# A change to a kernel

A Trainium2 kernel in Tile for eight cores. Each change is traced through the code before it is run; then its result is given, and at the end why.

## The inputs

From the reference program:

~~~python
kernel_name = 'mk_adj_preln_d2_adj_64_8a1050'
~~~

The reference program's inputs, by name, type and shape, before any split over the cores:

~~~text
x: bfloat16 [4096, 64]
adj: bfloat16 [4096, 4096]
L0_gnn_weight: bfloat16 [64, 64]
L0_gnn_bias: bfloat16 [64]
L1_gnn_weight: bfloat16 [64, 64]
L1_gnn_bias: bfloat16 [64]
~~~

## The kernel

This version passes the check below.

~~~python
import numpy as np
import ml_dtypes
from contextlib import ExitStack
from concourse import mybir
import concourse.bass as bass
F32 = mybir.dt.float32
BF = mybir.dt.bfloat16
F32R = mybir.dt.float32r
I16 = mybir.dt.int16
AF = mybir.ActivationFunctionType
ALU = mybir.AluOpType
AX = mybir.AxisListType
N = 4096
NB = 32
OWN = 4
C = 64
KF = 70
KU = 66
LN_EPS = 1e-5
CREG = 2.0 ** -10
BIG = 1e10
VMAX = float(2.0 * np.arctanh(np.float64(np.float32(1.0 - 1e-5))))
TINY = 6e-8
GRP = [list(range(8))]
QOFF = {3: 0, 2: 4096, 1: 7168, 0: 9216}
NF = 10240
SLOTS = [(3, 4, 4), (3, 0, 4), (2, 4, 4), (2, 0, 4), (1, 0, 8), (0, 0, 8)]
def input_shard_spec():
    eight = ("core_a", "core_b", "hbm")
    return {"adj": (eight, None), "x": (eight, None)}
def _consts():
    ident = np.eye(128, dtype=np.float32)
    tri = 12800.0 * ident - 128.0 * np.tril(np.ones((128, 128), np.float32), -1)
    cw = np.zeros((128, 32), np.float32)
    for b in range(NB):
        for k in range(16):
            cw[k, b] = -128.0 if 2 * k > b else 0.0
            cw[32 + k, b] = -128.0 if 2 * k + 1 > b else 0.0
    sel = np.zeros((128, 2), np.float32)
    sel[64, 0] = sel[96, 0] = 1.0
    sel[64:66, 1] = 1.0
    a = np.concatenate([ident, tri, cw, sel], axis=1)
    return a.astype(ml_dtypes.bfloat16)
class _Pinned:
    def __init__(self, tc, eng):
        self._tc, self._eng = tc, eng
    def __getattr__(self, name):
        f = getattr(self._eng, name)
        def call(*a, **k):
            return self._tc.keep_in_program_order(f(*a, **k))
        return call
def kernel(tc, ins, outs):
    nc = tc.nc
    out = outs[0]
    x, adj = ins["x"], ins["adj"]
    cst = _consts()
    cdram = nc.inline_tensor(cst, name="cst")
    V, S, P, T = (_Pinned(tc, e) for e in (nc.vector, nc.scalar, nc.gpsimd, nc.tensor))
    with ExitStack() as es:
        pool = es.enter_context(tc.sbuf_pool(name="main", bufs=1))
        sm = es.enter_context(tc.sbuf_pool(name="small", bufs=1))
        wk = es.enter_context(tc.sbuf_pool(name="work", bufs=3))
        psE = es.enter_context(tc.psum_pool(name="psE", bufs=2))
        psC = es.enter_context(tc.psum_pool(name="psC", bufs=2))
        psA = es.enter_context(tc.psum_pool(name="psA", bufs=1))
        xo = pool.tile([128, OWN, C], BF, name="xo")
        nc.sync.dma_start(out=xo[:], in_=x[:, :].rearrange("(k p) c -> p k c", p=128))
        aT = pool.tile([128, NB, 512], BF, name="aT")
        def load_at(c):
            nc.sync.dma_start_transpose(out=aT[:, c * 8:(c + 1) * 8, :], in_=adj[:, c * 1024:(c + 1) * 1024])
        load_at(3)
        cb = pool.tile([128, cst.shape[1]], BF, name="cb")
        nc.scalar.dma_start(out=cb[:], in_=cdram[:, :])
        S.preload_act_table_set("abs_reciprocal_sqrt_and_small")
        w0b = pool.tile([128, C], BF, name="w0b")
        w1b = pool.tile([128, C], BF, name="w1b")
        for q in range(2):
            nc.sync.dma_start(out=w0b[64 * q:64 * q + 64, :], in_=ins["L0_gnn_weight"][:, :])
            nc.sync.dma_start(out=w1b[64 * q:64 * q + 64, :], in_=ins["L1_gnn_weight"][:, :])
        bb = pool.tile([128, 2, C], BF, name="bb")
        nc.sync.dma_start(out=bb[:, 0, :], in_=ins["L0_gnn_bias"][:].unsqueeze(0).to_broadcast([128, C]))
        nc.sync.dma_start(out=bb[:, 1, :], in_=ins["L1_gnn_bias"][:].unsqueeze(0).to_broadcast([128, C]))
        ident, tri = cb[:, 0:128], cb[:, 128:256]
        cw, sel = cb[:, 256:288], cb[:, 288:290]
        epst = pool.tile([128, 1], F32, name="epst")
        P.memset(epst[:], LN_EPS)
        XN = pool.tile([128, OWN, KF], F32, name="XN")
        YN = pool.tile([128, OWN, KF], F32, name="YN")
        P.memset(XN[:, :, 67:68], 1.0)
        P.memset(YN[:, :, 67:68], 0.5)
        zk = pool.tile([128, KU], BF, name="zk")
        P.memset(zk[:], 0.0)
        ones32 = pool.tile([128, 32], BF, name="ones32")
        P.memset(ones32[:], 1.0)
        ind = pool.tile([128, 16, 32], BF, name="ind")
        P.memset(ind[:], 0.0)
        P.memset(ind[:].rearrange("p k r -> p (k r)")[:, 0:512:33], 1.0)
        m2 = pool.tile([128, 2], F32R, name="m2")
        P.memset(m2[:].bitcast(F32), -2.0)
        identf = pool.tile([128, 128], F32, name="identf")
        P.tensor_copy(identf[:], ident)
        tdbs = pool.tile([128, 4, 512], BF, name="tdbs")
        P.memset(tdbs[64:128, :, :], 0.0)
        XF = pool.tile([128, 512], F32R, name="XF")
        YF = pool.tile([128, 2, 8, 256], F32R, name="YF")
        XA = pool.tile([128, 512], F32R, name="XA")
        P.memset(XA[64:128, :].bitcast(F32), 0.0)
        P.memset(XF[64:128, :].bitcast(F32), 0.0)
        V.memset(YF[64:128, 0, :, :].bitcast(F32), 0.0)
        P.memset(YF[64:128, 1, :, :].bitcast(F32), 0.0)
        R = pool.tile([128, NF], BF, name="R")
        RA = pool.tile([128, NF], BF, name="RA")
        SS = pool.tile([128, NF], BF, name="SS")
        mw = pool.tile([128, NB, 512], BF, name="mw")
        td = psA.tile([128, 512], F32, name="td")
        dgt = psA.tile([128, 512], F32, name="ag")
        tds = pool.tile([128, 512], F32, name="tds")
        def stats(Xc, nb, tg):
            st = sm.tile([128, nb, 6], F32, name="st" + tg)
            mv = sm.tile([128, nb, 2], F32, name="mv" + tg)
            for k in range(nb):
                V.bn_stats(st[:, k, :], Xc[:, k, :])
            for k in range(nb):
                V.bn_aggr(mv[:, k, :], st[:, k, :])
            return mv
        def mask(c):
            V.tensor_scalar(out=mw[:, c * 8:(c + 1) * 8, :], in0=aT[:, c * 8:(c + 1) * 8, :], scalar1=0.0, scalar2=None, op0=ALU.not_equal)
        def totals(c):
            if c < 3:
                T.matmul(td[0:32, :], ident[:, 0:32], tdbs[:, c + 1, :], start=True, stop=False, tile_position=(0, 0))
                T.matmul(td[32:64, :], ident[:, 32:64], tdbs[:, c + 1, :], start=True, stop=False, tile_position=(0, 32))
            for k in range(4 * c, 4 * c + 4):
                f, l = k == 12, k == 4 * c + 3
                T.matmul(td[0:32, :], ind[:, k, :], mw[:, 2 * k, :], start=f, stop=l, tile_position=(0, 0))
                T.matmul(td[32:64, :], ind[:, k, :], mw[:, 2 * k + 1, :], start=f, stop=l, tile_position=(0, 32))
                l = k == 3
                T.matmul(dgt[64:96, :], ones32[:], aT[:, 2 * k, :], start=f, stop=l, tile_position=(0, 64))
                T.matmul(dgt[96:128, :], ones32[:], aT[:, 2 * k + 1, :], start=f, stop=l, tile_position=(0, 96))
        cts = {}
        def relu_mm(b):
            cts[b] = psC.tile([128, 512], F32, name="ct")
            T.matmul(cts[b][:], tri, mw[:, b, :], start=True, stop=False)
            T.matmul(cts[b][:], cw[:, b:b + 1].to_broadcast([128, 128]), tdbs[:, b // 8, :], start=False, stop=True)
        def relu(b, eng):
            o = mw[:, b, :].bitcast(I16)
            if eng is S:
                S.activation(o, cts[b][:], AF.Relu)
            else:
                V.tensor_scalar(out=o, in0=cts[b][:], scalar1=0.0, scalar2=None, op0=ALU.max)
        mv = stats(xo, OWN, "o")
        ro = sm.tile([128, OWN], F32, name="ro")
        S.activation(ro[:], mv[:, :, 1], AF.Abs_reciprocal_sqrt, bias=epst[:])
        zo = sm.tile([128, OWN, C], F32, name="zo")
        ho = pool.tile([128, OWN, C], BF, name="ho")
        sq = sm.tile([128, OWN, C], F32, name="sq")
        x2o = pool.tile([128, OWN], F32, name="x2o")
        for k in range(OWN):
            V.tensor_scalar(out=zo[:, k, :], in0=xo[:, k, :], scalar1=mv[:, k, 0:1], scalar2=ro[:, k:k + 1],
                            op0=ALU.subtract, op1=ALU.mult)
        for k in range(OWN):
            V.tensor_scalar(out=ho[:, k, :], in0=zo[:, k, :], scalar1=0.0, scalar2=None, op0=ALU.max)
            if k % 2 == 0:
                S.activation(sq[:, k, :], ho[:, k, :], AF.Square, accum_out=x2o[:, k:k + 1])
        for k in (1, 3):
            V.scalar_tensor_tensor(out=sq[:, k, :], in0=ho[:, k, :], scalar=1.0, in1=ho[:, k, :], op0=ALU.mult, op1=ALU.mult,
                                   accum_out=x2o[:, k:k + 1])
        omx = pool.tile([128, OWN], F32, name="omx")
        V.tensor_scalar(out=omx[:], in0=x2o[:], scalar1=-1.0, scalar2=1.0, op0=ALU.mult, op1=ALU.add)
        ax = sm.tile([128, OWN], F32, name="ax")
        V.tensor_scalar(out=ax[:], in0=x2o[:], scalar1=1.0 + CREG, scalar2=1e-9, op0=ALU.mult, op1=ALU.add)
        dd = sm.tile([128, OWN], F32, name="dd")
        V.tensor_scalar(out=dd[:], in0=omx[:], scalar1=0.0, scalar2=TINY, op0=ALU.is_equal, op1=ALU.mult)
        V.tensor_tensor(out=dd[:], in0=dd[:], in1=omx[:], op=ALU.add)
        alo = pool.tile([128, OWN], F32, name="alo")
        V.reciprocal(out=alo[:], in_=dd[:])
        V.tensor_scalar(out=YN[:, :, 68], in0=dd[:], scalar1=0.0, scalar2=None, op0=ALU.is_gt)
        V.tensor_scalar(out=YN[:, :, 69], in0=dd[:], scalar1=0.0, scalar2=None, op0=ALU.is_lt)
        V.tensor_tensor(out=YN[:, :, 0:64], in0=ho[:], in1=alo[:].unsqueeze(2).to_broadcast([128, OWN, C]), op=ALU.mult)
        V.tensor_copy(YN[:, :, 64:66], alo[:].unsqueeze(2).to_broadcast([128, OWN, 2]))
        V.tensor_tensor(out=YN[:, :, 66], in0=alo[:], in1=x2o[:], op=ALU.mult)
        V.tensor_scalar(out=XN[:, :, 0:64], in0=YN[:, :, 0:64], scalar1=-2.0, scalar2=None, op0=ALU.mult)
        V.tensor_tensor(out=ax[:], in0=ax[:], in1=alo[:], op=ALU.mult)
        V.tensor_scalar(out=XN[:, :, 66], in0=alo[:], scalar1=1.0 + CREG, scalar2=None, op0=ALU.mult)
        axh = sm.tile([128, OWN], BF, name="axh")
        V.tensor_copy(axh[:], ax[:])
        V.tensor_scalar(out=XN[:, :, 68], in0=YN[:, :, 69], scalar1=BIG, scalar2=None, op0=ALU.mult)
        V.tensor_scalar(out=XN[:, :, 69], in0=YN[:, :, 68], scalar1=BIG, scalar2=None, op0=ALU.mult)
        V.tensor_copy(XN[:, :, 64], axh[:])
        V.tensor_tensor(out=XN[:, :, 65], in0=ax[:], in1=axh[:], op=ALU.subtract)
        yown = pool.tile([KF, 512], F32R, name="yown")
        yps = psE.tile([128, 2, 512], F32, name="e")
        for q in (1, 0):
            for k in (2 * q, 2 * q + 1):
                T.transpose(yps[0:KF, q, (k % 2) * 128:(k % 2 + 1) * 128], YN[:, k, :], identf[:])
            S.activation(yown[:, 256 * q:256 * q + 256], yps[0:KF, q, 0:256], AF.Copy)
        P.tensor_copy(YF[0:1, 0, 0, 0:1], aT[0:1, 31, 0:1])
        xps = psE.tile([128, 2, 512], F32, name="e")
        for k in range(OWN):
            T.transpose(xps[0:KF, 0, k * 128:(k + 1) * 128], XN[:, k, :], identf[:])
        S.activation(XA[0:68, :], xps[0:68, 0, :], AF.Copy)
        S.activation(XF[0:KF, :], xps[0:KF, 0, :], AF.Copy)
        aab = pool.tile([128, OWN], F32, name="aab")
        V.scalar_tensor_tensor(out=aab[:], in0=alo[:], scalar=-1.0, in1=alo[:], op0=ALU.mult, op1=ALU.max)
        Hown = pool.tile([128, OWN, KU], BF, name="Hown")
        HB = pool.tile([128, 8 * OWN * KU + 32], BF, name="HB")
        P.memset(HB[:, 8 * OWN * KU:], 0.0)
        HBv = HB[:, 0:8 * OWN * KU].rearrange("p (r f) -> p r f", r=8)
        ub = sm.tile([128, OWN], F32, name="ub")
        V.scalar_tensor_tensor(out=ub[:], in0=x2o[:], scalar=1.0, in1=aab[:], op0=ALU.add, op1=ALU.mult)
        V.tensor_tensor(out=Hown[:, :, 0:64], in0=ho[:], in1=aab[:].unsqueeze(2).to_broadcast([128, OWN, C]), op=ALU.mult)
        V.tensor_copy(Hown[:, :, 64], ub[:])
        V.tensor_tensor(out=Hown[:, :, 65], in0=ub[:], in1=Hown[:, :, 64], op=ALU.subtract)
        with tc.collective(replica_groups=GRP, shared_outs=[YF[:]], sems=2) as cc:
            for q in (1, 0):
                cc.remote_dma_broadcast_einops(YF[0:KF, q, :, :], yown[:, 256 * q:256 * q + 256], remote_sem=cc.sems[q], repeat="R p f -> S p R f")
            for q in (1, 0):
                cc.wait_inc(cc.sems[q], 16, acquire=[YF[0:KF, q, :, :]])
        hops = psC.tile([128, 512], F32, name="ct")
        for k in range(OWN):
            for q in range(2):
                T.matmul(hops[64 * q:64 * q + 64, k * 128:(k + 1) * 128], ho[:, k, :], ident, start=True, stop=True, tile_position=(0, 64 * q))
        hoT = pool.tile([128, 512], BF, name="hoT")
        V.tensor_copy(hoT[:], hops[:])
        hwps = psC.tile([128, OWN, C], F32, name="ct")
        for k in range(OWN):
            T.matmul(hwps[:, k, :], hoT[0:64, k * 128:(k + 1) * 128], w0b[0:64, :], start=True, stop=True)
        hW = pool.tile([128, OWN, C], F32, name="hW")
        V.tensor_copy(hW[:], hwps[:])
        mask(3)
        P.tensor_tensor(out=yown[0:1, 0:512:256], in0=YF[0:1, 0, 7, 0:1].to_broadcast([1, 2]), in1=YF[0:1, 1, 7, 0:1].to_broadcast([1, 2]), op=ALU.add)
        P.tensor_copy(aT[0:1, 0:24:8, 0], yown[0:1, 0:1].to_broadcast([1, 3]))
        load_at(2)
        load_at(1)
        load_at(0)
        w0f = pool.tile([128, C], F32R, name="w0f")
        P.tensor_copy(w0f[:], w0b[:])
        w1f = pool.tile([128, C], F32R, name="w1f")
        P.tensor_scalar(out=w1f[:], in0=w1b[:], scalar1=2.0 ** 27, scalar2=None, op0=ALU.mult)
        selt = pool.tile([128, 1], F32, name="selt")
        P.tensor_copy(selt[:], sel[:, 0:1])
        selr = pool.tile([128, 2], F32R, name="selr")
        P.tensor_copy(selr[:], sel[:, 1:2].to_broadcast([128, 2]))
        identr = pool.tile([128, 128], F32R, name="identr")
        P.tensor_copy(identr[:], ident)
        aTq = aT[:].rearrange("p (r b) i -> p r b i", b=4)
        pq = {}
        qq = {}
        es_ = {}
        class Slot:
            def __init__(self, i):
                self.b, self.r0, self.nr = SLOTS[i]
                self.W = 128 * (self.b + 1)
                self.off = QOFF[self.b] + self.r0 * self.W
                self.width = self.nr * self.W
                self.per_bank = 512 // self.W
                self.tw = min(self.width, 2 * self.per_bank * self.W)
                self.nt = self.width // self.tw
            def of(self, t):
                return t[:, self.off:self.off + self.width]
            def part(self, t, j, base=None):
                o = self.off if base is None else base
                v = t[:, o + j * self.tw:o + (j + 1) * self.tw]
                return v.rearrange("p (k f) -> p k f", k=2)
            def rv(self, ap):
                return ap.rearrange("p (r f) -> p r f", f=self.W)
        SL = [Slot(i) for i in range(6)]
        def emm(i, j, mv, add):
            sl = SL[i]
            e = psE.tile([128, 2, 512], F32, name="e")
            es_[i, j] = e[:, :, 0:sl.per_bank * sl.W]
            sp = sl.part(SS, j)
            for bank in range(2):
                for m in range(sl.per_bank):
                    r = sl.r0 + (2 * j + bank) * sl.per_bank + m
                    o = e[:, bank, m * sl.W:(m + 1) * sl.W]
                    w = YF[:, sl.b // 2, r, (sl.b % 2) * 128:(sl.b % 2 + 1) * 128]
                    T.matmul(o, w, mv[:, 0:sl.W], start=True, stop=not add)
                    if add:
                        T.matmul(o, ident, sp[:, bank, m * sl.W:(m + 1) * sl.W], start=False, stop=True)
        def square(i, j):
            pq[i, j] = wk.tile([128, 2, 512], F32, name="pq", tag="pv")
            S.activation(pq[i, j][:, :, 0:SL[i].tw // 2], es_[i, j], AF.Square)
        def qop(i, j):
            if j == 0:
                qq[i] = wk.tile([128, 2048], BF, name="q", bufs=4)
            V.tensor_scalar(out=SL[i].part(qq[i], j, 0), in0=pq[i, j][:, :, 0:SL[i].tw // 2], scalar1=0.25, scalar2=1e-8,
                            op0=ALU.subtract, op1=ALU.max)
        def rop(i):
            S.activation(SL[i].of(R), qq[i][:, 0:SL[i].width], AF.Abs_reciprocal_sqrt)
        def sop(i, eng):
            eng.tensor_tensor(out=SL[i].of(SS), in0=qq[i][:, 0:SL[i].width], in1=SL[i].of(R), op=ALU.mult)
        def ra(i, eng):
            sl = SL[i]
            eng.tensor_tensor(out=sl.rv(sl.of(RA)), in0=sl.rv(sl.of(R)), in1=aTq[:, sl.r0:sl.r0 + sl.nr, sl.b, 0:sl.W], op=ALU.mult)
        side = {0: (3, [], [("t", 3)], []),
                1: (None, [31], [30, 29], [28]),
                2: (None, [27], [26, ("m", 2)], [25]),
                3: (2, [24], [("t", 2), ("m", 1)], []),
                4: (1, [23], [22, ("t", 1), 21], [20]),
                5: (0, [("m", 0)], [19, ("T", 0)], [18])}
        pool_s = (0, 1)
        ra_at = {0: (0,), 2: (1,), 3: (2,), 4: (3,), 5: (4, 5)}
        def do(items, eng):
            for it in items:
                if it[0] == "m":
                    mask(it[1])
                elif it[0] == "t":
                    V.tensor_copy(tdbs[0:64, it[1], :], td[0:64, :])
                else:
                    S.activation(tdbs[0:64, it[1], :], td[0:64, :], AF.Copy)
        order = [(i, j) for i in range(6) for j in range(SL[i].nt)]
        emm(0, 0, XA, False)
        emm(0, 1, XA, False)
        square(0, 0)
        square(0, 1)
        qop(0, 0)
        for i in range(6):
            tot, pre, post, act = side[i]
            nxt = [] if i == 5 else [(i + 1, j) for j in range(SL[i + 1].nt)]
            if nxt:
                emm(*nxt[0], XA, False)
                square(*nxt[0])
            rl = [b for b in act + pre + post if not isinstance(b, tuple)]
            if SL[i].nt > 1:
                qop(i, 1)
            for b in rl[:1]:
                relu_mm(b)
                relu(b, S if b in act else V)
            rop(i)
            if len(nxt) > 1:
                emm(*nxt[1], XA, False)
                square(*nxt[1])
            for b in pre:
                if isinstance(b, tuple):
                    do([b], V)
                elif b != rl[0]:
                    relu_mm(b)
                    relu(b, V)
            if nxt:
                qop(*nxt[0])
            if i > 0 and i - 1 not in pool_s:
                sop(i - 1, V)
            if tot is not None and not [b for b in post if not isinstance(b, tuple)]:
                totals(tot)
                tot = None
            for b in post:
                if isinstance(b, tuple):
                    if b[0] in "tT" and tot is not None:
                        totals(tot)
                        tot = None
                    do([b], V)
                elif b != rl[0]:
                    relu_mm(b)
                    relu(b, V)
            if i in pool_s:
                sop(i, P)
            for k in ra_at.get(i, ()):
                if k == 1:
                    P.tensor_copy(HB[0:1, 8 * OWN * KU:8 * OWN * KU + 3], aT[0:1, 0:24:8, 511])
                    with tc.collective(replica_groups=GRP, shared_outs=[HB[:]], sems=1) as cc:
                        cc.remote_dma_broadcast_einops(HBv, Hown[:].rearrange("p a b -> p (a b)"), remote_sem=cc.sems[0], repeat="R p f -> S p R f")
                        cc.wait_inc(cc.sems[0], 16, acquire=[HB[:]])
                ra(k, P)
        sop(5, V)
        S.activation(tds[64:128, :], dgt[64:128, :], AF.Copy)
        S.preload_act_table_set("natural_log")
        ag = psA.tile([128, 512], F32, name="ag")
        vts = {}
        Fs = {b: SS[:, QOFF[b]:QOFF[b] + 1024 * b].rearrange("p (r f) -> p r f", r=8) for b in (3, 2, 1)}
        Fr = {b: RA[:, QOFF[b]:QOFF[b] + 1024 * b].rearrange("p (r f) -> p r f", r=8) for b in (3, 2, 1)}
        hb_of = lambda r, b: HB[:, (4 * r + b) * KU:(4 * r + b + 1) * KU]
        def finish(i):
            sl = SL[i]
            v = vts[i][:, 0:sl.width]
            V.tensor_scalar(out=v, in0=v, scalar1=VMAX, scalar2=None, op0=ALU.min)
            if sl.b:
                n = 128 * sl.b
                V.tensor_tensor(out=Fs[sl.b][:, sl.r0:sl.r0 + sl.nr, :], in0=sl.rv(v)[:, :, 0:n], in1=sl.rv(sl.of(R))[:, :, 0:n], op=ALU.mult)
            V.tensor_tensor(out=v, in0=v, in1=sl.of(RA), op=ALU.mult)
        def aggm(i):
            sl = SL[i]
            for r in range(sl.nr):
                T.matmul(ag[0:KU, 0:sl.W], hb_of(sl.r0 + r, sl.b), vts[i][:, r * sl.W:(r + 1) * sl.W], start=False, stop=False)
        def send(b):
            with tc.collective(replica_groups=GRP, shared_outs=[Fr[b]], sems=1) as cc:
                (rs,) = cc.sems
                cc.remote_dma_broadcast_einops(Fr[b], Fs[b], remote_sem=rs, rearrange="R P S F -> S P R F")
                cc.wait_inc(rs, 16, acquire=[Fr[b]])
        mrs = {}
        def recv_t(b, a):
            ct = psC.tile([128, 8, 128], BF, name="ct")
            for r in range(8):
                T.transpose(ct[:, r, :], Fr[b][:, r, a * 128:(a + 1) * 128], ident)
            mrs[b, a] = wk.tile([128, 8, 128], BF, name="mr")
            V.tensor_tensor(out=mrs[b, a][:], in0=ct[:], in1=aTq[:, :, a, b * 128:(b + 1) * 128], op=ALU.mult)
        def recv_agg(b, a):
            for r in range(8):
                T.matmul(ag[0:KU, b * 128:(b + 1) * 128], hb_of(r, a), mrs[b, a][:, r, :], start=False, stop=False)
        late = list(range(17, -1, -1))
        def lates(n):
            out_ = [late.pop(0) for _ in range(min(n, len(late)))]
            return out_
        def tiles(i):
            sl = SL[i]
            vts[i] = wk.tile([128, 2048], BF, name="vt", tag="pv")
            for j in range(sl.nt):
                emm(i, j, XF, j == 0)
                bs = lates(1 if i == 0 and j == 0 else 2)
                for b in bs[:1]:
                    relu_mm(b)
                src = es_[i, j]
                if j:
                    z = wk.tile([128, 2, 512], F32, name="z", tag="q", bufs=4)
                    src = z[:, :, 0:sl.tw // 2]
                    V.tensor_tensor(out=src, in0=es_[i, j], in1=sl.part(SS, j), op=ALU.add)
                S.activation(sl.part(vts[i], j, 0), src, AF.Ln, scale=2.0)
                for k, b in enumerate(bs):
                    if k:
                        relu_mm(b)
                    relu(b, S)
        tiles(0)
        tiles(1)
        finish(0)
        dgp = psC.tile([128, OWN], F32, name="ct")
        for k in range(OWN):
            T.matmul(dgp[:, k:k + 1], tds[64:128, k * 128:(k + 1) * 128], selt[64:128, 0:1], start=True, stop=True)
        kk = pool.tile([128, OWN], F32, name="kk")
        k1 = pool.tile([128, OWN], F32, name="k1")
        V.tensor_scalar(out=kk[:], in0=dgp[:], scalar1=1e-8, scalar2=-2.0, op0=ALU.max, op1=ALU.mult)
        V.reciprocal(out=kk[:], in_=kk[:])
        lam = sm.tile([128, OWN], F32, name="lam")
        V.scalar_tensor_tensor(out=lam[:], in0=omx[:], scalar=1e-15, in1=aab[:], op0=ALU.max, op1=ALU.mult)
        V.tensor_tensor(out=kk[:], in0=kk[:], in1=lam[:], op=ALU.mult)
        V.scalar_tensor_tensor(out=k1[:], in0=kk[:], scalar=-1.0, in1=omx[:], op0=ALU.mult, op1=ALU.mult)
        tiles(2)
        finish(1)
        send(3)
        T.matmul(ag[0:KU, :], zk[:], hoT[:], start=True, stop=False)
        aggm(0)
        tiles(3)
        finish(2)
        aggm(1)
        tiles(4)
        finish(3)
        send(2)
        aggm(2)
        recv_t(3, 0)
        tiles(5)
        finish(4)
        send(1)
        recv_t(3, 1)
        recv_agg(3, 0)
        aggm(3)
        for b in lates(18):
            relu_mm(b)
            relu(b, S)
        recv_t(3, 2)
        recv_agg(3, 1)
        finish(5)
        aggm(4)
        recv_agg(3, 2)
        recv_t(2, 0)
        recv_t(2, 1)
        aggm(5)
        recv_agg(2, 0)
        recv_agg(2, 1)
        recv_t(1, 0)
        recv_agg(1, 0)
        T.matmul(ag[0:KU, :], zk[:], hoT[:], start=False, stop=True)
        S.preload_act_table_set("abs_reciprocal_sqrt_and_small")
        agt = wk.tile([128, 2, 512], F32R, name="agt", tag="q", bufs=4)
        prt = wk.tile([128, 2, 512], F32R, name="prt", tag="q", bufs=4)
        ags, prod = agt[:, 0, :], prt[:, 0, :]
        S.activation(ags[0:KU, :], ag[0:KU, :], AF.Copy)
        V.tensor_tensor(out=prod[0:64, :], in0=ag[0:64, :], in1=hoT[0:64, :], op=ALU.mult)
        at = psE.tile([128, 2, 512], F32, name="e")
        up = psC.tile([128, OWN, 2], F32, name="ct")
        for k in range(OWN):
            ks = slice(k * 128, (k + 1) * 128)
            T.matmul(at[:, 0, k * C:(k + 1) * C], ags[0:64, ks], w0f[0:64, :], start=True, stop=True)
        for k in range(OWN):
            ks = slice(k * 128, (k + 1) * 128)
            T.matmul(up[:, k, :], prod[0:64, ks], m2[0:64, :], start=True, stop=False)
            T.matmul(up[:, k, :], ags[0:KU, ks], selr[0:KU, :], start=False, stop=True)
        dm = psE.tile([128, 2, 512], F32, name="e")
        def keep_warm(n):
            for k in range(n):
                T.matmul(dm[:, k % 2, :], ident, mw[:, k, :], start=True, stop=True)
        keep_warm(20)
        tr = pool.tile([128, OWN, C], F32, name="tr")
        ta = pool.tile([128, OWN, C], F32, name="ta")
        k2 = sm.tile([128, OWN], F32, name="k2")
        for k in range(OWN):
            V.scalar_tensor_tensor(out=ta[:, k, :], in0=at[:, 0, k * C:(k + 1) * C], scalar=k1[:, k:k + 1], in1=bb[:, 0, :], op0=ALU.mult, op1=ALU.add)
        V.tensor_tensor(out=k2[:], in0=up[:, :, 0], in1=kk[:], op=ALU.mult)
        n2 = sm.tile([128, OWN], F32, name="n2")
        for k in range(OWN):
            V.scalar_tensor_tensor(out=tr[:, k, :], in0=hW[:, k, :], scalar=k2[:, k:k + 1], in1=ta[:, k, :], op0=ALU.mult, op1=ALU.add)
            S.activation(sq[:, k, :], tr[:, k, :], AF.Square, accum_out=n2[:, k:k + 1])
        n = sm.tile([128, OWN], F32, name="n")
        rn = sm.tile([128, OWN], F32, name="rn")
        V.tensor_scalar(out=n[:], in0=n2[:], scalar1=1e-30, scalar2=None, op0=ALU.max)
        S.activation(rn[:], n[:], AF.Abs_reciprocal_sqrt, scale=2.0 ** 24)
        S.preload_act_table_set("exp_and_others")
        V.scalar_tensor_tensor(out=n[:], in0=n[:], scalar=2.0 ** 12, in1=rn[:], op0=ALU.mult, op1=ALU.mult)
        th = sm.tile([128, OWN], F32, name="th")
        S.activation(th[:], n[:], AF.Tanh)
        V.scalar_tensor_tensor(out=th[:], in0=th[:], scalar=2.0 ** 12, in1=rn[:], op0=ALU.mult, op1=ALU.mult)
        S.preload_act_table_set("abs_reciprocal_sqrt_and_small")
        x1 = pool.tile([128, OWN, C], F32, name="x1")
        for k in range(OWN):
            V.scalar_tensor_tensor(out=x1[:, k, :], in0=tr[:, k, :], scalar=th[:, k:k + 1], in1=xo[:, k, :], op0=ALU.mult, op1=ALU.add)
        mv = stats(x1, OWN, "o")
        ro = sm.tile([128, OWN], F32, name="ro2")
        S.activation(ro[:], mv[:, :, 1], AF.Abs_reciprocal_sqrt, bias=epst[:])
        mr = sm.tile([128, OWN], F32, name="mr")
        V.scalar_tensor_tensor(out=mr[:], in0=mv[:, :, 0], scalar=-1.0, in1=ro[:], op0=ALU.mult, op1=ALU.mult)
        hb = pool.tile([128, OWN, C], BF, name="hb")
        zb = sm.tile([128, OWN, C], BF, name="zb")
        for k in range(OWN):
            if k >= 2:
                S.activation(hb[:, k, :], x1[:, k, :], AF.Relu, bias=mr[:, k:k + 1], scale=ro[:, k:k + 1])
            else:
                V.tensor_scalar(out=zb[:, k, :], in0=x1[:, k, :], scalar1=ro[:, k:k + 1], scalar2=mr[:, k:k + 1], op0=ALU.mult, op1=ALU.add)
        V.tensor_scalar(out=hb[:, 0:2, :], in0=zb[:, 0:2, :], scalar1=0.0, scalar2=None, op0=ALU.max)
        sup = wk.tile([128, 8, OWN * C], BF, name="sup", tag="q", bufs=4)
        with tc.collective(replica_groups=GRP, shared_outs=[sup[:]], sems=1) as cc:
            (recv,) = cc.sems
            cc.remote_dma_broadcast_einops(sup[:], hb[:].rearrange("p a b -> p (a b)"), remote_sem=recv, repeat="R p f -> S p R f")
            cc.wait_inc(recv, 16, acquire=[sup[:]])
        V.tensor_tensor(out=x1[:], in0=x1[:], in1=bb[:, 1:2, :].to_broadcast([128, OWN, C]), op=ALU.add)
        xtp = psC.tile([128, 512], F32, name="ct")
        for k in range(OWN):
            T.transpose(xtp[0:64, k * 128:(k + 1) * 128], x1[:, k, :], identf[:])
        fx = wk.tile([128, 2, 512], F32R, name="fx", tag="q", bufs=4)
        ax_ = [wk.tile([128, 2, 512], F32R, name="ax%d" % q, tag="q", bufs=4)[:, 0, 0:256] for q in range(2)]
        x1T = fx[0:64, 0, :]
        V.tensor_copy(x1T, xtp[0:64, :])
        keep_warm(5)
        acc = psC.tile([128, 512], F32, name="ct")
        for b in range(NB):
            h2 = b % 2
            T.matmul(acc[64 * h2:64 * h2 + 64, :], sup[:, b // 4, (b % 4) * C:(b % 4 + 1) * C], mw[:, b, :],
                     start=(b < 2), stop=(b >= NB - 2), tile_position=(0, 64 * h2))
        av = acc[:].rearrange("p (i t) -> p t i", t=2)
        V.tensor_copy(ax_[0], av[:, 0, :])
        S.activation(ax_[1], av[:, 1, :], AF.Copy)
        op = psE.tile([128, 2, 512], F32, name="e")
        opv = op[:, 0, 0:256].rearrange("p (k c) -> p k c", c=C)
        for k in range(OWN):
            T.matmul(opv[:, k, :], x1T[:, k::OWN], identr[0:64, 0:64], start=True, stop=False)
            T.matmul(opv[:, k, :], ax_[k % 2][:, k // 2::2], w1f[:], start=False, stop=True)
        ob = pool.tile([128, OWN * C], BF, name="ob")
        V.tensor_copy(ob[:], op[:, 0, 0:256])
        fin = wk.tile([128, 8, OWN * C], BF, name="fin", tag="q", bufs=4)
        with tc.collective(replica_groups=GRP, shared_outs=[fin[:]], sems=1) as cc:
            (recv,) = cc.sems
            cc.remote_dma_broadcast_einops(fin[:], ob[:], remote_sem=recv, repeat="R p f -> S p R f")
            cc.wait_inc(recv, 16, acquire=[fin[:]])
        ov = out[:, :].rearrange("(r p k) c -> p r (k c)", r=8, p=128)
        nc.sync.dma_start(out=ov[:, 0:4, :], in_=fin[:, 0:4, :])
        nc.scalar.dma_start(out=ov[:, 4:8, :], in_=fin[:, 4:8, :])
~~~

## The check

Each version is built for the chip and then run in the instruction-level simulator with its race detector on. The run must end, and the outputs must be finite and agree with the reference within bounds. A version can fail by a data race, a semaphore race, a deadlock, NaN or inf, wrong values, a read of memory that it has not written, or a refusal by the build. The simulator fills memory that was never written with NaN and refuses most reads of bytes that still belong to an earlier tile. Tile gives a tile its slot at its first write; tiles of one tag take their slots in the order in which the code first writes them, while other ready work may be reordered; a deadlock over slots is found when the kernel is built.

## Change 1, to the kernel above

~~~diff
--- before.py
+++ after.py
@@ -84,10 +84,22 @@
         cw, sel = cb[:, 256:288], cb[:, 288:290]
         epst = pool.tile([128, 1], F32, name="epst")
         P.memset(epst[:], LN_EPS)
+        YF = pool.tile([128, 2, 8, 256], F32R, name="YF")
+        V.memset(YF[64:128, 0, :, :].bitcast(F32), 0.0)
+        P.memset(YF[64:128, 1, :, :].bitcast(F32), 0.0)
         XN = pool.tile([128, OWN, KF], F32, name="XN")
         YN = pool.tile([128, OWN, KF], F32, name="YN")
         P.memset(XN[:, :, 67:68], 1.0)
         P.memset(YN[:, :, 67:68], 0.5)
+        identf = pool.tile([128, 128], F32, name="identf")
+        P.tensor_copy(identf[:], ident)
+        XF = pool.tile([128, 512], F32R, name="XF")
+        XA = pool.tile([128, 512], F32R, name="XA")
+        P.memset(XA[64:128, :].bitcast(F32), 0.0)
+        P.memset(XF[64:128, :].bitcast(F32), 0.0)
+        HB = pool.tile([128, 8 * OWN * KU + 32], BF, name="HB")
+        P.memset(HB[:, 8 * OWN * KU:], 0.0)
+        P.tensor_copy(YF[0:1, 0, 0, 0:1], aT[0:1, 31, 0:1])
         zk = pool.tile([128, KU], BF, name="zk")
         P.memset(zk[:], 0.0)
         ones32 = pool.tile([128, 32], BF, name="ones32")
@@ -97,17 +109,8 @@
         P.memset(ind[:].rearrange("p k r -> p (k r)")[:, 0:512:33], 1.0)
         m2 = pool.tile([128, 2], F32R, name="m2")
         P.memset(m2[:].bitcast(F32), -2.0)
-        identf = pool.tile([128, 128], F32, name="identf")
-        P.tensor_copy(identf[:], ident)
         tdbs = pool.tile([128, 4, 512], BF, name="tdbs")
         P.memset(tdbs[64:128, :, :], 0.0)
-        XF = pool.tile([128, 512], F32R, name="XF")
-        YF = pool.tile([128, 2, 8, 256], F32R, name="YF")
-        XA = pool.tile([128, 512], F32R, name="XA")
-        P.memset(XA[64:128, :].bitcast(F32), 0.0)
-        P.memset(XF[64:128, :].bitcast(F32), 0.0)
-        V.memset(YF[64:128, 0, :, :].bitcast(F32), 0.0)
-        P.memset(YF[64:128, 1, :, :].bitcast(F32), 0.0)
         R = pool.tile([128, NF], BF, name="R")
         RA = pool.tile([128, NF], BF, name="RA")
         SS = pool.tile([128, NF], BF, name="SS")
@@ -188,12 +191,11 @@
         V.tensor_copy(XN[:, :, 64], axh[:])
         V.tensor_tensor(out=XN[:, :, 65], in0=ax[:], in1=axh[:], op=ALU.subtract)
         yown = pool.tile([KF, 512], F32R, name="yown")
-        yps = psE.tile([128, 2, 512], F32, name="e")
         for q in (1, 0):
-            for k in (2 * q, 2 * q + 1):
-                T.transpose(yps[0:KF, q, (k % 2) * 128:(k % 2 + 1) * 128], YN[:, k, :], identf[:])
-            S.activation(yown[:, 256 * q:256 * q + 256], yps[0:KF, q, 0:256], AF.Copy)
-        P.tensor_copy(YF[0:1, 0, 0, 0:1], aT[0:1, 31, 0:1])
+            yps = psC.tile([128, 512], F32, name="ct")
+            for k in range(2):
+                T.transpose(yps[0:KF, k * 128:(k + 1) * 128], YN[:, 2 * q + k, :], identf[:])
+            S.activation(yown[:, 256 * q:256 * q + 256], yps[0:KF, 0:256], AF.Copy)
         xps = psE.tile([128, 2, 512], F32, name="e")
         for k in range(OWN):
             T.transpose(xps[0:KF, 0, k * 128:(k + 1) * 128], XN[:, k, :], identf[:])
@@ -202,8 +204,6 @@
         aab = pool.tile([128, OWN], F32, name="aab")
         V.scalar_tensor_tensor(out=aab[:], in0=alo[:], scalar=-1.0, in1=alo[:], op0=ALU.mult, op1=ALU.max)
         Hown = pool.tile([128, OWN, KU], BF, name="Hown")
-        HB = pool.tile([128, 8 * OWN * KU + 32], BF, name="HB")
-        P.memset(HB[:, 8 * OWN * KU:], 0.0)
         HBv = HB[:, 0:8 * OWN * KU].rearrange("p (r f) -> p r f", r=8)
         ub = sm.tile([128, OWN], F32, name="ub")
         V.scalar_tensor_tensor(out=ub[:], in0=x2o[:], scalar=1.0, in1=aab[:], op0=ALU.add, op1=ALU.mult)
@@ -292,14 +292,14 @@
         def ra(i, eng):
             sl = SL[i]
             eng.tensor_tensor(out=sl.rv(sl.of(RA)), in0=sl.rv(sl.of(R)), in1=aTq[:, sl.r0:sl.r0 + sl.nr, sl.b, 0:sl.W], op=ALU.mult)
-        side = {0: (3, [], [("t", 3)], []),
-                1: (None, [31], [30, 29], [28]),
-                2: (None, [27], [26, ("m", 2)], [25]),
-                3: (2, [24], [("t", 2), ("m", 1)], []),
-                4: (1, [23], [22, ("t", 1), 21], [20]),
-                5: (0, [("m", 0)], [19, ("T", 0)], [18])}
-        pool_s = (0, 1)
-        ra_at = {0: (0,), 2: (1,), 3: (2,), 4: (3,), 5: (4, 5)}
+        side = {0: (3, [], [("t", 3), 31], []),
+                1: (None, [30], [29, 28], [27]),
+                2: (None, [26], [("m", 2)], [25]),
+                3: (2, [24], [("t", 2), ("m", 1), 23], []),
+                4: (1, [22], [21, ("t", 1), ("m", 0)], [20, 19]),
+                5: (0, [18], [17, ("T", 0), 16, 15], [14, 13])}
+        pool_s = (0, 1, 2, 3)
+        ra_at = {0: (0,), 4: (1, 2), 5: (3,)}
         def do(items, eng):
             for it in items:
                 if it[0] == "m":
@@ -320,20 +320,24 @@
             if nxt:
                 emm(*nxt[0], XA, False)
                 square(*nxt[0])
-            rl = [b for b in act + pre + post if not isinstance(b, tuple)]
+            early = (act + pre + post)[0]
+            early = None if isinstance(early, tuple) else early
             if SL[i].nt > 1:
                 qop(i, 1)
-            for b in rl[:1]:
-                relu_mm(b)
-                relu(b, S if b in act else V)
+            if early is not None:
+                relu_mm(early)
+                relu(early, S if early in act else V)
             rop(i)
             if len(nxt) > 1:
                 emm(*nxt[1], XA, False)
                 square(*nxt[1])
+            for b in [b for b in act if b != early]:
+                relu_mm(b)
+                relu(b, S)
             for b in pre:
                 if isinstance(b, tuple):
                     do([b], V)
-                elif b != rl[0]:
+                elif b != early:
                     relu_mm(b)
                     relu(b, V)
             if nxt:
@@ -349,7 +353,7 @@
                         totals(tot)
                         tot = None
                     do([b], V)
-                elif b != rl[0]:
+                elif b != early:
                     relu_mm(b)
                     relu(b, V)
             if i in pool_s:
@@ -369,18 +373,20 @@
         Fs = {b: SS[:, QOFF[b]:QOFF[b] + 1024 * b].rearrange("p (r f) -> p r f", r=8) for b in (3, 2, 1)}
         Fr = {b: RA[:, QOFF[b]:QOFF[b] + 1024 * b].rearrange("p (r f) -> p r f", r=8) for b in (3, 2, 1)}
         hb_of = lambda r, b: HB[:, (4 * r + b) * KU:(4 * r + b + 1) * KU]
+        ms = {}
         def finish(i):
             sl = SL[i]
             v = vts[i][:, 0:sl.width]
             V.tensor_scalar(out=v, in0=v, scalar1=VMAX, scalar2=None, op0=ALU.min)
+            ms[i] = wk.tile([128, 2048], BF, name="m", tag="q", bufs=4)
+            V.tensor_tensor(out=ms[i][:, 0:sl.width], in0=v, in1=sl.of(RA), op=ALU.mult)
             if sl.b:
                 n = 128 * sl.b
                 V.tensor_tensor(out=Fs[sl.b][:, sl.r0:sl.r0 + sl.nr, :], in0=sl.rv(v)[:, :, 0:n], in1=sl.rv(sl.of(R))[:, :, 0:n], op=ALU.mult)
-            V.tensor_tensor(out=v, in0=v, in1=sl.of(RA), op=ALU.mult)
         def aggm(i):
             sl = SL[i]
             for r in range(sl.nr):
-                T.matmul(ag[0:KU, 0:sl.W], hb_of(sl.r0 + r, sl.b), vts[i][:, r * sl.W:(r + 1) * sl.W], start=False, stop=False)
+                T.matmul(ag[0:KU, 0:sl.W], hb_of(sl.r0 + r, sl.b), ms[i][:, r * sl.W:(r + 1) * sl.W], start=False, stop=False)
         def send(b):
             with tc.collective(replica_groups=GRP, shared_outs=[Fr[b]], sems=1) as cc:
                 (rs,) = cc.sems
@@ -396,31 +402,57 @@
         def recv_agg(b, a):
             for r in range(8):
                 T.matmul(ag[0:KU, b * 128:(b + 1) * 128], hb_of(r, a), mrs[b, a][:, r, :], start=False, stop=False)
-        late = list(range(17, -1, -1))
+        late = list(range(12, -1, -1))
         def lates(n):
-            out_ = [late.pop(0) for _ in range(min(n, len(late)))]
-            return out_
-        def tiles(i):
+            for _ in range(n):
+                relu_mm(late[0])
+                relu(late.pop(0), S)
+        def tiles(i, n):
             sl = SL[i]
             vts[i] = wk.tile([128, 2048], BF, name="vt", tag="pv")
             for j in range(sl.nt):
                 emm(i, j, XF, j == 0)
-                bs = lates(1 if i == 0 and j == 0 else 2)
-                for b in bs[:1]:
-                    relu_mm(b)
-                src = es_[i, j]
-                if j:
-                    z = wk.tile([128, 2, 512], F32, name="z", tag="q", bufs=4)
-                    src = z[:, :, 0:sl.tw // 2]
-                    V.tensor_tensor(out=src, in0=es_[i, j], in1=sl.part(SS, j), op=ALU.add)
-                S.activation(sl.part(vts[i], j, 0), src, AF.Ln, scale=2.0)
-                for k, b in enumerate(bs):
-                    if k:
-                        relu_mm(b)
-                    relu(b, S)
-        tiles(0)
-        tiles(1)
+            S.activation(sl.part(vts[i], 0, 0), es_[i, 0], AF.Ln, scale=2.0)
+            if sl.nt > 1:
+                z = wk.tile([128, 2, 512], F32, name="z", tag="q", bufs=4)
+                zv = z[:, :, 0:sl.tw // 2]
+                V.tensor_tensor(out=zv, in0=es_[i, 1], in1=sl.part(SS, 1), op=ALU.add)
+                lates(1)
+                S.activation(sl.part(vts[i], 1, 0), zv, AF.Ln, scale=2.0)
+                lates(n - 1)
+            else:
+                lates(n)
+        tiles(0, 2)
+        tiles(1, 3)
         finish(0)
+        ra(4, V)
+        tiles(2, 2)
+        finish(1)
+        send(3)
+        T.matmul(ag[0:KU, :], zk[:], hoT[:], start=True, stop=False)
+        aggm(0)
+        ra(5, V)
+        tiles(3, 2)
+        finish(2)
+        aggm(1)
+        tiles(4, 2)
+        finish(3)
+        send(2)
+        aggm(2)
+        recv_t(3, 0)
+        tiles(5, 0)
+        finish(4)
+        send(1)
+        recv_t(3, 1)
+        recv_agg(3, 0)
+        aggm(3)
+        recv_t(3, 2)
+        recv_agg(3, 1)
+        finish(5)
+        aggm(4)
+        recv_agg(3, 2)
+        recv_t(2, 0)
+        lates(2)
         dgp = psC.tile([128, OWN], F32, name="ct")
         for k in range(OWN):
             T.matmul(dgp[:, k:k + 1], tds[64:128, k * 128:(k + 1) * 128], selt[64:128, 0:1], start=True, stop=True)
@@ -432,37 +464,9 @@
         V.scalar_tensor_tensor(out=lam[:], in0=omx[:], scalar=1e-15, in1=aab[:], op0=ALU.max, op1=ALU.mult)
         V.tensor_tensor(out=kk[:], in0=kk[:], in1=lam[:], op=ALU.mult)
         V.scalar_tensor_tensor(out=k1[:], in0=kk[:], scalar=-1.0, in1=omx[:], op0=ALU.mult, op1=ALU.mult)
-        tiles(2)
-        finish(1)
-        send(3)
-        T.matmul(ag[0:KU, :], zk[:], hoT[:], start=True, stop=False)
-        aggm(0)
-        tiles(3)
-        finish(2)
-        aggm(1)
-        tiles(4)
-        finish(3)
-        send(2)
-        aggm(2)
-        recv_t(3, 0)
-        tiles(5)
-        finish(4)
-        send(1)
-        recv_t(3, 1)
-        recv_agg(3, 0)
-        aggm(3)
-        for b in lates(18):
-            relu_mm(b)
-            relu(b, S)
-        recv_t(3, 2)
-        recv_agg(3, 1)
-        finish(5)
-        aggm(4)
-        recv_agg(3, 2)
-        recv_t(2, 0)
         recv_t(2, 1)
+        recv_agg(2, 0)
         aggm(5)
-        recv_agg(2, 0)
         recv_agg(2, 1)
         recv_t(1, 0)
         recv_agg(1, 0)
~~~

### Trace

1. Hunks in order.
 - Setup: `YF`, `identf`, `XF`, `XA` and `HB` with their memsets move up. So does the Pool copy `YF[0:1, 0, 0, 0:1]` from `aT[0:1, 31, 0:1]`.
 - `yps`: from one psE tile (tag `e`) to two psC tiles (tag `ct`), using columns 0:256.
 - The old `HB` lines go.
 - `side`, `pool_s`, `ra_at`: a new schedule of blocks, masks and products, with `HB`'s collective moving to i=4.
 - Loop: `early` replaces `rl[0]`, and the remaining `act` blocks get their own loop.
 - `finish`/`aggm`: the product goes to `ms[i]`, tag `q`, instead of in place.
 - `late`, `lates`, `tiles(i, n)`: new counts; both `emm` calls now precede the logs.
 - The tail: `ra(4, V)` and `ra(5, V)` are added, the `dgp` block moves later, and the calls are reordered.

2. Names in the setup. `identf` copies `ident`, defined from `cb` just above. The `YF` copy reads `aT` block 31, written by `load_at(3)` (blocks 24..31), issued before it. `HB` exists before `HBv` is formed. `XF` and `XA` rows 64:128 are cleared before the Copy activations write 0:70 and 0:68, so rows 68:128 or 70:128 stay zero. Pool's later memsets (`zk`, `ind`, `tdbs`) now wait for the adjacency load. That load depends on no Pool work, so the cost is only delay.

3. Does the moved copy still keep remote writes away from the first transpose? The Trainium skill's hang page says a core's transposes and remote writes must be kept apart. The copy still writes into `YF`, which is listed in `shared_outs=[YF[:]]`, before that collective, and it reads a block of the transpose's output. The other side, `P.tensor_copy(aT[0:1, 0:24:8, 0], ...)` ahead of `load_at(2)`, is untouched. For `HB`, the copy from `aT[0:1, 0:24:8, 511]` sits under `if k == 1`; `ra_at[4] = (1, 2)` contains 1, so copy and collective are both traced, exactly once. Its later place cannot precede the loads it reads.

4. `yps` in psC. First trip q=1: transposes of `YN[:, 2]` and `YN[:, 3]` fill columns 0:256, and the activation writes `yown[:, 256:512]`. Then q=0 uses `YN[:, 0]` and `YN[:, 1]` for 0:256. The mapping is as before. Each is one 2 KiB bank, and the next `ct` tile, `hops`, takes a bank released by an earlier activation.

5. Block schedule. Each block must be thresholded after its chunk's `totals`, with `tdbs[b // 8]` written.
 - i=0: `early` is None since the list begins with `("t", 3)`; post runs totals(3), writes `tdbs[3]`, then 31.
 - i=1: early 27 on S, then 30, 29, 28.
 - i=2: early 25 on S, then 26, mask(2).
 - i=3: early 24; post: totals(2) on unmodified 16..23, `tdbs[2]`, mask(1), 23.
 - i=4: early 20, then 19, 22, 21, totals(1), `tdbs[1]`, mask(0).
 - i=5: early 14, then 13, 18, 17, totals(0), `tdbs[0]` on S, 16, 15.
 Blocks 31..13 appear once each. Can totals(0) see a thresholded block of 0..7? Blocks 12..0 remain in `late`, used after the loop, so it cannot. Blocks 14 and 13 need `tdbs[1]`, written at i=4.

6. Late counts: 2 for tiles(0), 3 for tiles(1), 2 each for tiles(2), (3), (4), 0 for tiles(5), then `lates(2)`. That is 2+3+2+2+2+0+2 = 13, the length of `range(12, -1, -1)`. No pop from an empty list, and no raw mask left for the final `acc` products.

7. `SS` and `RA` coverage. `sop` runs on Pool for 0..3, on V for 4 (at i=5) and 5. `ra` runs for 0 (i=0), 1 and 2 (i=4), 3 (i=5) on Pool, then 4 and 5 on V. `finish(4)` and `finish(5)` follow their `ra`. All operands are SBUF, so Pool's lack of a PSUM port is no obstacle.

8. Does a received block overwrite `RA` too early, or `finish` overwrite `SS` too early? `Fr[3]` covers 0..3071 in slots 0 and 1, and `send(3)` follows `finish(1)`. `Fr[2]` covers 4096..6143, and `send(2)` follows `finish(3)`. `Fr[1]` covers 7168..8191, and `send(1)` follows `ra(4, V)` and `finish(4)`. For `SS`, finish(0) writes 1536..3071, overlapping slot 1's 0..2047; tiles(1) has already read it. finish(2) writes 5120..6143 against slot 3's 4096..5631; tiles(3) comes first. Tile orders the overlapping accesses.

9. Tag `q`, four slots, is the suspicious one because `ms` lives until `aggm`. The order of first writes is qq0..qq5 (0..5), z0 (6), z1 (7), ms0 (8), z2 (9), ms1 (10), z3 (11), ms2 (12), z4 (13), ms3 (14), ms4 (15), ms5 (16), agt (17), prt (18), sup (19), fx (20). It is enough for each that the tile four earlier, and those before it, have finished.
 - For z0, qq2: `sop(2, P)` in the loop. For z1 qq3, for ms0 qq4, for z2 qq5: all done by `sop(5, V)`.
 - For ms1 z0, for z3 z1: read already.
 - For ms2, ms0: `aggm(0)` stands before `tiles(3)`.
 - For z4, z2. For ms3, ms1: `aggm(1)` stands before `tiles(4)`.
 - For ms4, z3. For ms5, ms2: `aggm(2)` stands before `recv_t(3, 0)`.
 - For agt z4, for prt ms3, for sup ms4, for fx ms5: all aggregations come earlier.
 Within the loop, qq4 needs `sop(0, P)` and qq5 needs `sop(1, P)`, both earlier on Pool. Every release precedes its claimant in program order, so the pinned engines have no cycle here.

10. Other tags. `pv`, three slots: vts3, vts4, vts5 need vts0, vts1, vts2, whose last uses are finish(0), (1), (2), all earlier. Tag `e`, two slots: `tiles` takes both, and the next call's `emm(i, 0)` needs the earlier log, already written. `mr`, three slots: (2,0), (2,1), (1,0) need recv_agg (3,0), (3,1), (3,2), each earlier. `ct`: each is consumed before the second next is taken, `dgp` included.

11. Do cross-core waits add a cycle? `aggm(0)` waits for `HB`, whose collective at i=4 depends on `Hown` and the loads, not on any later send. The collective order YF, HB, 3, 2, 1, `sup`, `fin` is the same on every core.

12. Values and accumulation. `ms` holds the same clamped product, and `Fs` still uses clamped v before any `RA` product. `ag` opens with the `zk` matmul before `aggm(0)` and closes with the last one; its bank follows `dgt`, whose reader is the `tds` activation. `dgp` reads only `tds[64:128]`, the part written. `kk` and `k1` are still formed before `ta` and `k2` use them. `ms` has the 4096-byte size of tag `q`, so space does not grow.

13. Weighing. No fault was found. The riskiest access is `ms[2]`'s claim on a slot of tag `q`, with `aggm(0)` standing ahead of `tiles(3, 2)` and `finish(2)`; next is the moved `HB` collective, closed by the `k == 1` guard. The forecast is a pass, with residual risk in unseen collective machinery.

Verdict before the run: it passes the check (chance of passing: 86 in 100).

### Result

The version passed the check.

## Why change 1 passed

A near version read memory that it had not written, or went out of bounds:

~~~text
concourse.bass_interp.WorkerFailure: Worker process crashed during simulation: 1 (exit code 1), 2 (exit code 1), 3 (exit code 1), 4 (exit code 1), 5 (exit code 1), 6 (exit code 1), 7 (exit code 1), 8 (exit code 1)
Worker 1 raised RuntimeError: Attempt to read data for sbuf tensor tdbs_155 (id: 24) accessed memory that's partially uninitialized
(The other workers' errors are in this exception's `raised`, and on stderr.)
~~~

From that version to this one:

~~~diff
--- before.py
+++ after.py
@@ -321,15 +321,16 @@
                 emm(*nxt[0], XA, False)
                 square(*nxt[0])
-            rl = [b for b in act + pre + post if not isinstance(b, tuple)]
+            early = (act + pre + post)[0]
+            early = None if isinstance(early, tuple) else early
             if SL[i].nt > 1:
                 qop(i, 1)
-            for b in rl[:1]:
-                relu_mm(b)
-                relu(b, S if b in act else V)
+            if early is not None:
+                relu_mm(early)
+                relu(early, S if early in act else V)
             rop(i)
             if len(nxt) > 1:
                 emm(*nxt[1], XA, False)
                 square(*nxt[1])
-            for b in act[1:]:
+            for b in [b for b in act if b != early]:
                 relu_mm(b)
                 relu(b, S)
@@ -337,5 +338,5 @@
                 if isinstance(b, tuple):
                     do([b], V)
-                elif b != rl[0]:
+                elif b != early:
                     relu_mm(b)
                     relu(b, V)
@@ -353,5 +354,5 @@
                         tot = None
                     do([b], V)
-                elif b != rl[0]:
+                elif b != early:
                     relu_mm(b)
                     relu(b, V)
~~~

`relu_mm(b)` reads all 128 partitions of `tdbs[:, b // 8, :]`. The setup memset fills only `tdbs[64:128, :, :]`; rows 0:64 come from the `("t", c)` item (`("T", 0)` for chunk 0), which runs after `totals(c)`. So a block may not be issued before its chunk's item. That rule comes from the code; the check refuses reads of unwritten memory.

The new `side[0] = (3, [], [("t", 3), 31], [])` puts block 31 behind its tuple. The near version has the same table, since the diff between the two does not touch it. Its `rl` drops tuples, so `rl[:1]` is `[31]`. It issued `relu_mm(31)` before `totals(3)` and the copy, with `tdbs[0:64, 3, :]` still unwritten. The message names `tdbs_155` as "partially uninitialized", which matches half-written rows. It names neither slice nor block, but the two versions differ in effect only at i=0: at i=1 to 5 `early` equals `rl[0]`, and the two `act` loops issue the same blocks. So the hoisted 31 is the reader.

In this version `early = (act + pre + post)[0]` is a tuple at i=0, hence `None`. The post loop then runs `totals(3)`, the copy and only afterwards 31, since `b != early` holds.

The kernel before the change used the same `rl` safely: its `side[0]` held no block, and each later stage's first block belonged to a chunk already copied.

On a chip. No chip run of this version is shown, and a pass in the simulator leaves that open.

The trace in hindsight. The forecast was right. Step 5 decided it: "`early` is None since the list begins with `("t", 3)`", then `totals(3)`, `tdbs[3]` and 31; its remaining block order recounts correctly (31..13 once each). Step 6's 13 and step 9's slot indices also recount.

A false detail, step 10: "`tiles` takes both". `tiles(5, 0)` has `nt` 1 (width 1024, `tw` 1024) and takes one `e` tile; the conclusion stands. Step 9's list of tag `q` is incomplete: after `fx` come `ax_[0]`, `ax_[1]` and `fin` (21 to 23); the tiles four earlier, `agt`, `prt` and `sup`, are all read earlier. Step 12's "before any `RA` product" is wrong as an order of lines: `finish` now writes the `ms[i]` product ahead of `Fs`. That product no longer overwrites `v`, so the value in `Fs` is the same.

Step 13 ranked `ms[2]` as riskiest, while the near run failed at the place step 5 had closed. Its "residual risk in unseen collective machinery" rests on unprinted code; the pass settles it for the simulator only.

To carry over. When a schedule table mixes compute items with items that produce their inputs, and a loop hoists one item, check that the hoist cannot carry a consumer past its producer on the first trip.
